# A change to a kernel

A Trainium2 kernel in raw Bass. Each change is traced through the code before it is run; then its result is given, and at the end why.

## The inputs

From the reference program:

~~~python
kernel_name = 'mk_xattn_ffn_d2_seqx_r4_88db03'
~~~

The reference program's inputs, by name, type and shape:

~~~text
x: float32 [8, 512, 256]
ctx_1024: float32 [8, 512, 256]
mask_BxS2_bf1: bool [8, 512]
L0_xattn_Wq: float32 [256, 256]
L0_xattn_bq: float32 [256]
L0_xattn_Wk: float32 [256, 256]
L0_xattn_bk: float32 [256]
L0_xattn_Wv: float32 [256, 256]
L0_xattn_bv: float32 [256]
L0_xattn_Wo: float32 [256, 256]
L0_xattn_bo: float32 [256]
L0_ffn_gate_w: float32 [16, 256]
L0_ffn_e_bias: float32 [16]
L0_ffn_gate_proj: float32 [16, 128, 256]
L0_ffn_up_proj: float32 [16, 128, 256]
L0_ffn_down_proj: float32 [16, 256, 128]
L0_ffn_shared_gate_w: float32 [128, 256]
L0_ffn_shared_up_w: float32 [128, 256]
L0_ffn_shared_down_w: float32 [256, 128]
L1_xattn_gm: float32 [256]
L1_xattn_bm: float32 [256]
L1_xattn_gl: float32 [256]
L1_xattn_bl: float32 [256]
L1_xattn_Wq: float32 [256, 1024]
L1_xattn_Wk: float32 [256, 1024]
L1_xattn_Wv: float32 [256, 1024]
L1_xattn_Wo: float32 [1024, 256]
L1_ffn_gate_w: float32 [8, 256]
L1_ffn_w_gate: float32 [8, 256, 352]
L1_ffn_w_up: float32 [8, 256, 352]
L1_ffn_w_down: float32 [8, 352, 256]
L1_ffn_sw_gate: float32 [256, 704]
L1_ffn_sw_up: float32 [256, 704]
L1_ffn_sw_down: float32 [704, 256]
~~~

## The kernel

This version passes the check below. Parts that the changes do not touch are left out, as marked.

~~~python
from contextlib import ExitStack
import concourse.bass as bass
from concourse import mybir
P = 128
B, S, D = 8, 512, 256
TPB = S // P
NT = B * TPB
DC = D // P
EPS = 1e-5
H0 = 16
HD0 = D // H0
STRIDE = 16
KPH = S // STRIDE
SCALE0 = HD0 ** -0.5
E0, G0, I0 = 16, 4, 128
PG0 = E0 // G0
TOPG0, TOPK0 = 2, 4
N0 = E0 + 1
H1, HD1 = 16, 64
INNER = H1 * HD1
KEYS = 2 * S
# ... lines 22 to 24 left out
NQUAD = H1 // 4
# ... lines 26 to 37 left out
HI, LO = 0, 1
PASSES = [(LO, HI), (HI, LO), (HI, HI)]
class Counted:
    def __init__(self, sem, base=0):
        self.sem, self.base, self.n = sem, base, 0
    def done(self, instruction, by=1):
# ... lines 44 to 48 left out
def scope(nc, ctx):
    def sb(name, shape, dt=F32):
        return ctx.enter_context(nc.sbuf_tensor(name, shape, dt))
    def ps(name, shape, dt=F32):
        return ctx.enter_context(nc.psum_tensor(name, shape, dt))
    taken = []
    def sem(name):
        taken.append(nc.alloc_semaphore(name=name))
        return taken[-1]
    def give_back():
        if taken:
            nc.clear_and_free_semaphores(taken)
            nc.all_engine_barrier()
    ctx.callback(give_back)
    return sb, ps, sem
def ln_sems(sem, tag):
    return {n: sem(f"{tag}_{n}") for n in ("stats", "cleared", "moments", "var", "sd", "rstd", "xhat")}
def ln_vector(dve, s, n, src, st, mv, ve, rs, dst):
    for t in range(TPB):
        dve.bn_stats(st[:, t, :], src(t)).then_inc(s["stats"], 1)
    dve.wait_ge(s["stats"], n * TPB + TPB)
    dve.memset(ve[:, :], 0.0).then_inc(s["cleared"], 1)
    for t in range(TPB):
        dve.bn_aggr(mv[:, t, :], st[:, t, :]).then_inc(s["moments"], 1)
    dve.wait_ge(s["moments"], n * TPB + TPB)
    dve.wait_ge(s["cleared"], n + 1)
    dve.tensor_scalar(ve[:, :], mv[:, :, 1], EPS, None, ALU.add).then_inc(s["var"], 1)
    dve.wait_ge(s["sd"], n + 1)
    dve.reciprocal(rs[:, :], ve[:, :]).then_inc(s["rstd"], 1)
    dve.wait_ge(s["rstd"], n + 1)
    for t in range(TPB):
        dve.tensor_scalar(dst(t), src(t), mv[:, t, 0:1], rs[:, t:t + 1], ALU.subtract,
                          ALU.mult).then_inc(s["xhat"], 1)
def ln_scalar(act, s, n, ve):
    act.wait_ge(s["var"], n + 1)
    act.activation(ve[:, :], ve[:, :], ACT.Sqrt).then_inc(s["sd"], 1)
# ... lines 85 to 92 left out
def layer0_attention(nc, io, res, ident):
    with ExitStack() as ctx:
        sb, ps, sem = scope(nc, ctx)
        xT = sb("a_xT", [P, DC, B * S])
        cT = sb("a_cT", [P, DC, B * S])
        with ExitStack() as inner:
            sb1, ps1, sem1 = scope(nc, inner)
            cin = sb1("a_cin", [P, 2, TPB, D])
            xh = sb1("a_xh", [P, 2, TPB, D])
            ahead = sb1("a_ahead", [P, 4])
# ... lines 103 to 111 left out
            x_turned, c_turned, x_out, c_out = (sem1(f"a_{n}") for n in ("x_turned", "c_turned", "x_out", "c_out"))
            with nc.Block() as block:
                @block.sync
                def _(sp):
                    def load(b, k):
                        sp.dma_start(res[:, bass.ds(b * TPB, TPB), :],
                                     io["x"][bass.ds(b, 1)].rearrange("b (t p) d -> p (b t) d", p=P)
                                     ).then_inc(x_in[k], 16)
                    def emit(b, i, k):
                        if not (isinstance(b, int) and b >= B - 2):
                            sp.wait_ge(ls["xhat"], TPB * (b + 1))
# ... lines 123 to 127 left out
                def _(pool):
                    with pool.Fori(0, B // 2) as i:
                        for k in range(2):
                            b = 2 * i + k
                            pool.wait_ge(c_out, b + 1)
                            for t in range(TPB):
                                hpt = P // KPH
# ... lines 135 to 139 left out
                def _(dve):
                    for k in range(2):
                        dve.memset(ahead[:, k:k + 1], 0.0).then_inc(x_out, 1)
# ... lines 143 to 146 left out
                    def emit(b, i, k):
# ... lines 148 to 150 left out
                        dve.tensor_copy(xT[:, :, bass.ds(b * S, S)], px[k][:, :, :]).then_inc(x_out, 1)
# ... lines 152 to 154 left out
                def _(act):
                    for k in range(2):
                        act.copy(ahead[:, 2 + k:3 + k], ident[:, 0:1]).then_inc(c_out, 1)
                    def emit(b, i, k):
# ... lines 159 to 161 left out
                        act.copy(cT[:, :, bass.ds(b * S, S)], pc[k][:, :, :]).then_inc(c_out, 1)
# ... lines 163 to 165 left out
                def _(pe):
                    with pe.Fori(0, B // 2) as i:
                        for k in range(2):
# ... lines 169 to 171 left out
                            for t in range(TPB):
                                for c in range(DC):
                                    last = pe.transpose(pc[k][:, c, t * P:(t + 1) * P],
                                                        cin[:, k, t, c * P:(c + 1) * P], ident[:, :])
                            last.then_inc(c_turned, 1)
                            pe.wait_ge(ls["xhat"], TPB * (b + 1))
                            pe.wait_ge(x_out, b + 1)
                            for t in range(TPB):
                                for c in range(DC):
                                    last = pe.transpose(px[k][:, c, t * P:(t + 1) * P],
                                                        xh[:, k, t, c * P:(c + 1) * P], ident[:, :])
                            last.then_inc(x_turned, 1)
        with ExitStack() as inner:
            sb2, ps2, sem2 = scope(nc, inner)
            w = {n: sb2(f"a_w{n}", [P, DC, D]) for n in "qkvo"}
            bias = {n: sb2(f"a_b{n}", [P, DC]) for n in "qkv"}
            bqs = sb2("a_bqs", [P, DC])
            bo = sb2("a_bo", [P, D])
            own = sb2("a_own", [P, S // 2])
            KT = sb2("a_KT", [P, 2, DC, S // 2])
            VT = sb2("a_VT", [P, DC, S // 2])
            QT = sb2("a_QT", [P, 2, DC, S])
            Vk = sb2("a_Vk", [P, 2, 4, P])
            sc = sb2("a_sc", [P, 2, S])
            pr = sb2("a_pr", [P, 2, S])
            mx = sb2("a_mx", [P, 2, H0])
            sm = sb2("a_sm", [P, 2, H0])
# ... lines 199 to 206 stand in the diff
            pQ = ps2("a_pQ", [P, DC, S])
            pS = ps2("a_pS", [P, 2, S])
            pT = ps2("a_pT", [P, 2, S])
            (w_in, own_ready, bqs_ready, k_done, k_ready, v_done, v_ready, vk_turned, vk_ready, q_done, q_ready,
             s_done, max_ready, shifted, exp_ready, sum_ready, rcp_ready, probs_ready, p_turned, p_ready, pv_done,
             o_ready, y_done, y_added, biased) = (sem2("a_" + n) for n in (
# ... lines 213 to 220 stand in the diff
                @block.sync
                def _(sp):
                    for n in "qkvo":
                        sp.dma_start(w[n][:, :, :], io[f"w{n}0"]).then_inc(w_in, 16)
# ... lines 225 to 232 stand in the diff
                    pool.wait_ge(own_ready, 1)
                    v = own[:, :].rearrange("p (h j) -> p h j", j=KPH)
                    pool.affine_select(out=v, in_=v, compare_op=ALU.is_ge, fill=0.0, base=0,
                                       pattern=[[-HD0, H0 // 2], [0, KPH]], channel_multiplier=1).then_inc(own_ready, 1)
                    pool.wait_ge(own_ready, 2)
                    pool.affine_select(out=v, in_=v, compare_op=ALU.is_ge, fill=0.0, base=HD0 - 1,
                                       pattern=[[HD0, H0 // 2], [0, KPH]], channel_multiplier=-1).then_inc(own_ready, 1)
                    pool.wait_ge(w_in, 128)
                    for b in range(B):
                        r = res[:, b * TPB:(b + 1) * TPB, :]
                        pool.tensor_tensor(r, r, bo[:, :].rearrange("p (o d) -> p o d", o=1).to_broadcast([P, TPB, D]),
                                           ALU.add).then_inc(biased, 1)
                    pool.dma_start(m8[:, :], io["mask"]).then_inc(m_in, 16)
                    pool.wait_ge(m_in, 16)
                    pool.memset(mrow[:, S:KEYS].bitcast(F32), 0.0).then_inc(m_ready, 1)
                    pool.tensor_scalar(mrow[:, 0:S].rearrange("b (h j) -> b j h", j=KPH),
                                       m8[:, :].rearrange("b (j h) -> b j h", h=STRIDE), -1.0, MASKED, ALU.add, ALU.mult
# ... lines 250 to 271 stand in the diff
                        if not known(b, 0):
                            if m == 0:
                                pe.wait_ge(k_ready, 2 * b)
                            else:
                                pe.wait_ge(vk_ready, b)
                        for c in range(DC):
                            for k in range(DC):
                                last = pe.matmul(pKV[:, m, c * 256:(c + 1) * 256],
                                                 w["kv"[m]][:, k, c * P:(c + 1) * P],
                                                 cT[:, k, bass.ds(b * S + c * 256, 256)],
                                                 start=(k == 0), stop=(k == DC - 1))
                        last.then_inc(done, 1)
                    def project_q(b):
                        if not known(b, 0, 1):
                            pe.wait_ge(o_ready, 2 * b - 2)
                        for c in range(DC):
                            for k in range(DC):
                                last = pe.matmul(pQ[:, c, :], w["q"][:, k, c * P:(c + 1) * P],
                                                 xT[:, k, bass.ds(b * S, S)], start=(k == 0), stop=(k == DC - 1))
                        last.then_inc(q_done, 1)
                    def turn_values(b):
                        pe.wait_ge(v_ready, 2 * b + 2)
                        for kc in range(4):
                            last = pe.transpose(pKV[:, 1, kc * P:(kc + 1) * P],
                                                VT[:, kc // 2, (kc % 2) * P:(kc % 2 + 1) * P], ident[:, :])
# ... lines 297 to 325 left out
                    def emit(b, i, k):
# ... lines 327 to 354 left out
                        for t in range(TPB):
# ... lines 356 to 359 left out
                            if t % 2:
                                last.then_inc(y_done, 1)
                    for_batches(pe, emit)
                @block.vector
                def _(dve):
# ... lines 365 to 378 left out
                    def shift(b, qt):
# ... lines 380 to 383 left out
                        dve.tensor_tensor(heads(sc[:, k, :]), heads(pS[:, k, :]), each(mx[:, k, :]),
                                          ALU.subtract).then_inc(shifted, 1)
# ... lines 386 to 396 left out
                    def add_results(b):
                        dve.wait_ge(biased, b + 1)
                        for m in range(2):
                            dve.wait_ge(y_done, 2 * b + m + 1)
# ... lines 401 to 427 left out
                def _(act):
# ... lines 429 to 436 left out
                    def values(b, k):
                        act.wait_ge(vk_turned, b + 1)
                        act.copy(Vk[:, k, :, :].rearrange("p a d -> p (a d)"), pKV[:, 1, :]).then_inc(vk_ready, 1)
# ... lines 440 to 442 left out
                    def turned(b, qt):
# ... lines 444 to 450 left out
                    def emit(b, i, k):
# ... lines 452 to 465 left out
                        for c in range(DC):
                            act.wait_ge(pv_done, 2 * b + c + 1)
                            act.copy(OT[:, c, :], pQ[:, c, :]).then_inc(o_ready, 1)
                    for_batches(act, emit)
def moe_routes(nc, io, res, ident, XH, Wt, tag, E, route, rows=None):
    with ExitStack() as ctx:
        sb, ps, sem = scope(nc, ctx)
# ... lines 473 to 479 left out
        ahead = sb(f"{tag}_ahead", [P, 4])
# ... lines 481 to 483 left out
        gate_in, turned, x_copied, hi_done, lo_done, logits_done, rows_done = (
            sem(f"{tag}_{n}") for n in ("gate_in", "turned", "x_copied", "hi_done", "lo_done", "logits_done",
                                        "rows_done"))
        r = route(nc, io, sb, sem, pl, Wt, logits_done, tag)
        with nc.Block() as block:
# ... lines 489 to 493 left out
            def _(dve):
                def emit(b, i, k):
                    if not (isinstance(b, int) and b < 2):
                        dve.wait_ge(turned, b - 1)
# ... lines 498 to 502 left out
            def _(pool):
                r["gpsimd_first"](pool)
                for k in range(2):
                    pool.memset(ahead[:, k:k + 1], 0.0).then_inc(lo_done, 1)
# ... lines 507 to 515 left out
            def _(act):
                for k in range(2):
                    act.copy(ahead[:, 2 + k:3 + k], ident[:, 0:1]).then_inc(x_copied, 1)
                def emit(b, i, k):
                    if not (isinstance(b, int) and b == B - 1):
                        ln_scalar(act, ls, b + 1, ve)
                    act.wait_ge(turned, b + 1)
                    if rows is not None:
                        act.copy(rows[:, bass.ds(b * TPB, TPB), :], xh[:, k, :, :]).then_inc(rows_done, 1)
                    act.wait_ge(lo_done, b + 1)
                    act.wait_ge(logits_done, b + 1)
                    act.copy(xs[:, k, :, :], px[k][:, :, :]).then_inc(x_copied, 1)
                    act.wait_ge(x_copied, b + 3)
                    act.copy(XH[:, HI, :, bass.ds(b * S, S)], xs[:, k, :, :]).then_inc(hi_done, 1)
# ... lines 530 to 533 left out
            def _(pe):
# ... lines 535 to 539 left out
                def turn(b, k):
                    pe.wait_ge(ls["xhat"], TPB * (b + 1))
# ... lines 542 to 546 left out
                    last.then_inc(turned, 1)
# ... lines 548 to 593 left out
def route0(nc, io, sb, sem, pl, Wt, logits_done, tag):
# ... lines 595 to 601 left out
    def sync(sp):
        sp.dma_start(ebias[:, :], io["ebias"].partition_broadcast(P)).then_inc(bias_in, 16)
    def gpsimd_first(pool):
        pass
# ... lines 606 to 608 left out
    def vector(dve):
# ... lines 610 to 612 left out
        n = c.done(dve.tensor_tensor(ch[:, :].rearrange("p (t e) -> p t e", e=E0),
                                     sg[:, :].rearrange("p (t e) -> p t e", e=E0), over(ebias[:, :], NT, "ahead"),
# ... lines 615 to 626 left out
        chosen(dve, c, ch[:, :], E0, TOPK0, beats, rank[:, :], sel[:, :])
        weigh(dve, c, sg[:, :], sel[:, :], E0, tot[:, :], Wt, 1)
    return {"sync": sync, "gpsimd_first": gpsimd_first, "scalar": scalar, "vector": vector}
class Nothing:
    def sync(self, sp, added, n):
        pass
    def gpsimd(self, pool, u):
        pass
    def vector(self, dve, u, added, n):
        pass
    def before_add(self, dve):
# ... lines 638 to 643 stand in the diff
    NF = len(fch)
    UPE = B * NF
    GU = 2 * DC * F
    whole = F // P
    nsplit = 2 if F % P else 1
    AHEAD = 2
    with ExitStack() as ctx:
        sb, ps, sem = scope(nc, ctx)
        raw_gu = sb(f"{tag}_raw_gu", [P, GU])
        raw_d = sb(f"{tag}_raw_d", [P, NF, D])
        Wgu = [sb(f"{tag}_Wgu{k}", [P, 2, GU], F32R) for k in range(2)]
        Wd = [sb(f"{tag}_Wd{k}", [P, 2, NF, D], F32R) for k in range(2)]
# ... lines 656 to 658 left out
        ahead = sb(f"{tag}_ahead", [P, 16])
        pG = [ps(f"{tag}_pG{k}", [P, S]) for k in range(2)]
        pU = [ps(f"{tag}_pU{k}", [P, S]) for k in range(2)]
        pY = [ps(f"{tag}_pY{k}", [P, TPB, D]) for k in range(2)]
        (raw_gu_in, raw_d_in, w_hi, w_lo, gu_done, silu_done, mult_done, hi_done, lo_done, d_done, added) = (
            sem(f"{tag}_{n}") for n in ("raw_gu_in", "raw_d_in", "w_hi", "w_lo", "gu_done", "silu_done",
                                        "mult_done", "hi_done", "lo_done", "d_done", "added"))
# ... lines 666 to 674 left out
        tail = NX % 2 or 2
        loops = (NX - tail) // 2
# ... lines 677 to 685 left out
        with nc.Block() as block:
            @block.sync
            def _(sp):
                def load(e, first=False):
                    if not first:
                        sp.wait_ge(w_lo, NW * e)
                    sp.dma_start(raw_gu[:, :], io[f"{source}_gu"][bass.ds(e + skip, 1)].rearrange("a p n -> (a p) n")
                                 ).then_inc(raw_gu_in, 16)
                    if whole:
                        sp.dma_start(raw_d[:, 0:whole, :],
                                     io[f"{source}_d"][bass.ds(e + skip, 1), 0:whole * P].rearrange(
                                         "a (f p) d -> p (a f) d", p=P)).then_inc(raw_d_in, 16)
                    if F % P:
                        sp.dma_start(raw_d[0:F % P, whole:whole + 1, :], io[f"{source}_d"][
                            bass.ds(e + skip, 1), whole * P:F].rearrange("a p d -> p a d")).then_inc(raw_d_in, 16)
# ... lines 701 to 708 left out
            def _(pe):
                def gate_up(e, j, u):
# ... lines 711 to 713 left out
                    if u == 0:
                        pe.wait_ge(w_lo, NW * e + 1)
# ... lines 716 to 725 left out
                def down(e, j, u):
# ... lines 727 to 729 left out
                    if u == 0:
                        pe.wait_ge(w_lo, NW * (e + 1))
                    pe.wait_ge(lo_done, U + 1 + AHEAD)
                    if f == 0:
                        pe.wait_ge(added, TPB * (e * B + n) + TPB)
                    for t in range(TPB):
                        for m, (hp, wp) in enumerate(PASSES):
# ... lines 737 to 742 left out
                for k in range(2):
                    pe.matmul(pY[k][:, 0, 0:P], ident[:, :], ident[:, :], start=True, stop=True).then_inc(d_done, 1)
# ... lines 745 to 752 left out
            def _(act):
                def split(e, j):
                    act.wait_ge(d_done, e * UPE - UPE + AHEAD if not isinstance(e, int) or e > 1 else AHEAD)
                    act.wait_ge(raw_gu_in, 16 * (e + 1))
                    for m, (out, raw) in enumerate(pieces(j)):
                        if m == 1:
                            act.wait_ge(raw_d_in, 16 * nsplit * (e + 1))
                        act.copy(out[:, HI, :], raw).then_inc(w_hi, 1)
                split(0, 0)
                def emit(e, j, u, last):
                    n, f = divmod(u, NF)
                    fw = fch[f][1]
                    U = e * UPE + u
                    act.wait_ge(gu_done, U + 1)
                    act.wait_ge(mult_done, U + 1)
                    act.activation(sl[0:fw, u % 2, :], pG[u % 2][0:fw, :], ACT.Silu).then_inc(silu_done, 1)
                    act.wait_ge(mult_done, U + 1 + AHEAD)
                    act.wait_ge(d_done, U + 1)
# ... lines 771 to 776 stand in the diff
                for k in range(AHEAD):
                    pool.memset(ahead[:, k:k + 1], 0.0).then_inc(lo_done, 1)
                def split(e, j):
                    for m, (out, raw) in enumerate(pieces(j)):
                        pool.wait_ge(w_hi, NW * e + m + 1)
                        pool.tensor_tensor(out[:, LO, :], raw, out[:, HI, :].bitcast(F32), ALU.subtract
                                           ).then_inc(w_lo, 1)
                split(0, 0)
                def emit(e, j, u, last):
                    n, f = divmod(u, NF)
# ... lines 787 to 789 left out
                    pool.tensor_tensor(hs[0:fw, u % 2, LO, :], hf[0:fw, u % 2, :],
                                       hs[0:fw, u % 2, HI, :].bitcast(F32), ALU.subtract).then_inc(lo_done, 1)
                    if u == 1 and not (isinstance(e, int) and e == NX - 1):
                        split(e + 1, (j + 1) % 2)
                    beside.gpsimd(pool, u)
                for_units(pool, emit)
                beside.at_end(pool)
            @block.vector
            def _(dve):
                for k in range(AHEAD):
                    dve.memset(ahead[:, 2 + k:3 + k], 0.0).then_inc(mult_done, 1)
                for k in range(2 * TPB):
                    dve.memset(ahead[:, 4 + k:5 + k], 0.0).then_inc(added, 1)
# ... lines 803 to 810 left out
                def add(e, n):
                    dve.wait_ge(d_done, e * UPE + NF * (n + 1) + AHEAD)
                    dve.wait_ge(added, TPB * (e * B + n) + 2 * TPB)
                    beside.before_add(dve)
                    for t in range(TPB):
                        tile = n * TPB + t
                        dve.scalar_tensor_tensor(res[:, tile, :], pY[n % 2][:, t, :],
                                                 Wt[:, tile, bass.ds(e + column, 1)], res[:, tile, :], ALU.mult,
                                                 ALU.add).then_inc(added, 1)
                mult(0, 0, 0)
                def emit(e, j, u, last):
                    if not last:
                        mult(*next_pair(e, j, u))
# ... lines 824 to 837 stand in the diff
    lg, sel, rank = (sb(f"{tag}_{n}", [P, NT * E1]) for n in ("lg", "sel", "rank"))
    beats = [sb(f"{tag}_beats{k}", [P, NT * E1]) for k in range(2)]
    tot = sb(f"{tag}_tot", [P, NT])
    shifted, exp_done, steps = (sem(f"{tag}_{n}") for n in ("shifted", "exp_done", "steps"))
    def sync(sp):
        sp.wait_ge(zeros_ready, 1)
        sp.dma_start(slots_dram.rearrange("(n p) d -> p n d", p=P),
                     zeros[:, :].rearrange("p (o d) -> p o d", o=1).to_broadcast([P, NBLK, D])
                     ).then_inc(slots_cleared, 16)
        sp.wait_ge(slots_cleared, 16)
# ... lines 848 to 852 left out
    def vector(dve):
# ... lines 854 to 858 left out
        dve.tensor_tensor(by_token, pl[:, :, :], over(tot[:, :], E1, "last"), ALU.subtract).then_inc(shifted, 1)
# ... lines 860 to 868 left out
        weigh(dve, c, lg[:, :], sel[:, :], E1, tot[:, :], Wt, NS1)
# ... lines 870 to 878 left out
def layer1_plan(nc, picked, Wt, slot, wk, bexp):
    TE = NT * E1
    with ExitStack() as ctx:
        sb, ps, sem = scope(nc, ctx)
# ... lines 883 to 931 left out
                step(dve.tensor_tensor(v3(place), v3(place), over(start[:, :], NT, "ahead"), ALU.add))
# ... lines 933 to 948 left out
class Dispatch(Nothing):
    def __init__(self, sem, rows, slot, xslots):
        self.rows, self.slot, self.xslots, self.sent = rows, slot, xslots, 0
        self.scattered = sem("s_scattered")
    def gpsimd(self, pool, u):
        for _ in range(min(3, NT * TOPK1 - self.sent)):
            t, k = divmod(self.sent, TOPK1)
            pool.indirect_dma_start(self.xslots, bass.IndirectOffsetOnAxis(self.slot[:, k, t:t + 1], 0),
                                    self.rows[:, t, :], None).then_inc(self.scattered, 16)
# ... lines 958 to 961 left out
class Combine(Nothing):
    NBUF = 12
    def __init__(self, sb, sem, res, slot, wk, yslots, out):
        self.out, self.stored = out, sem("g_stored")
        self.res, self.slot, self.wk, self.yslots = res, slot, wk, yslots
        self.asked = self.summed = 0
        self.got = sb("g_got", [P, self.NBUF, D])
        self.fetched = [sem(f"g_fetched{k}") for k in range(self.NBUF)]
        self.weighed = sem("g_weighed")
    def sync(self, sp, added, n):
        for b in range(B):
            sp.wait_ge(added, n + TPB * (b + 1))
            sp.wait_ge(self.weighed, TPB * TOPK1 * (b + 1))
            sp.dma_start(self.out[b].rearrange("(t p) d -> p t d", p=P), self.res[:, b * TPB:(b + 1) * TPB, :]
                         ).then_inc(self.stored, 16)
        sp.wait_ge(self.stored, 16 * B)
# ... lines 978 to 987 left out
    def vector(self, dve, u, added, n_added):
        if u:
            dve.wait_ge(added, n_added)
# ... lines 991 to 993 left out
    def add(self, dve, upto):
        while self.summed < upto:
# ... lines 996 to 1000 left out
            dve.scalar_tensor_tensor(self.res[:, t, :], self.got[:, n % self.NBUF, :], self.wk[:, k, t:t + 1],
                                     self.res[:, t, :], ALU.mult, ALU.add).then_inc(self.weighed, 1)
# ... lines 1003 to 1006 left out
def layer1_blocks(nc, io, ident, bexp, xslots, yslots):
    with ExitStack() as ctx:
        sb, ps, sem = scope(nc, ctx)
# ... lines 1010 to 1020 left out
        x_turned, x_ready, gu_done, silu_done, h_ready, h_turned, hT_ready, y_done, y_ready = (
# ... lines 1022 to 1039 left out
        with nc.Block() as block:
            @block.sync
            def _(sp):
                def load(j, k):
                    sp.dma_start(x[:, k, :], xslots[bass.ds(j * P, P), :]).then_inc(x_in[k], 16)
                load(0, 0)
                load(1, 1)
                def emit(j, i, k):
# ... lines 1048 to 1050 left out
                    if within(j, 2, NBLK + 1):
                        sp.wait_ge(y_ready, j - 1)
                        sp.dma_start(yslots[bass.ds(j * P - 2 * P, P), :], y[:, k, :]).then_inc(y_out[k], 16)
# ... lines 1054 to 1062 left out
            def _(pe):
# ... lines 1064 to 1071 left out
                def emit(j, i, k):
# ... lines 1073 to 1094 left out
                    if within(j, 2, NBLK + 1):
# ... lines 1096 to 1103 left out
                        last.then_inc(y_done, 1)
                for_blocks(pe, emit)
            @block.scalar
            def _(act):
# ... lines 1108 to 1112 left out
                def copy_x(j, k):
                    act.wait_ge(x_turned, j + 1)
                    act.copy(xT[:, k, :, :].rearrange("p c n -> p (c n)"), pX[:, :]).then_inc(x_ready, 1)
                copy_x(0, 0)
                def emit(j, i, k):
# ... lines 1118 to 1124 left out
                    if within(j, 2, NBLK + 1):
                        act.wait_ge(y_done, j - 1)
                        if within(j, 4, NBLK + 1):
                            act.wait_ge(y_out[k], 16 * i - 16)
                        act.copy(y[:, k, :], pY[:, :]).then_inc(y_ready, 1)
                for_blocks(act, emit)
            @block.vector
            def _(dve):
                def emit(j, i, k):
# ... lines 1134 to 1138 left out
                    if within(j, 1, NBLK):
                        dve.wait_ge(h_turned, j)
                        if within(j, 3, NBLK + 1):
                            dve.wait_ge(y_done, j - 2)
# ... lines 1143 to 1146 left out
def layer1_ffn(nc, io, res, ident):
    xslots = nc.dram_tensor("x_slots", (NBLK * P, D), F32, kind="Internal").ap()
    yslots = nc.dram_tensor("y_slots", (NBLK * P, D), F32, kind="Internal").ap()
    with ExitStack() as ctx:
        sb, ps, sem = scope(nc, ctx)
        Wt = sb("m1_Wt", [P, NT, E1 + NS1])
        XH = sb("m1_XH", [P, 2, DC, B * S], F32R)
        slot = sb("m1_slot", [P, TOPK1, NT], mybir.dt.uint32)
        wk = sb("m1_wk", [P, TOPK1, NT])
        bexp = sb("m1_bexp", [P, NBLK], mybir.dt.int32)
        with ExitStack() as inner:
            sb1, _, sem1 = scope(nc, inner)
            rows = sb1("m1_rows", [P, NT, D])
            picked = sb1("m1_picked", [P, NT * E1])
            moe_routes(nc, io, res, ident, XH, Wt, "m1", E1,
                       lambda *a: route1(*a, picked, xslots), rows)
            layer1_plan(nc, picked, Wt, slot, wk, bexp)
            moe_experts(nc, io, res, ident, XH, Wt, "ea", 1, F1, "e1", 0, E1, Dispatch(sem1, rows, slot, xslots))
# ... lines 1165 to 1207 stand in the diff
            def _(pool):
                def emit(b, i, k):
                    for m in range(2):
                        pool.wait_ge(y_hi, 2 * b + m + 1)
                        pool.tensor_tensor(ys[:, k, m, LO, :, :], yf[:, k, m, :, :],
                                           ys[:, k, m, HI, :, :].bitcast(F32), ALU.subtract).then_inc(y_lo, 1)
                for_batches(pool, emit)
            @block.scalar
            def _(act):
                def root(b):
                    act.wait_ge(var, 2 * b + 2)
                    act.activation(ve[:, :, :], ve[:, :, :], ACT.Sqrt).then_inc(sd, 1)
                def emit(b, i, k):
                    if isinstance(b, int) and b == 0:
                        root(0)
                        act.wait_ge(gb_in, 16)
# ... lines 1224 to 1227 left out
                    for m in range(2):
                        act.wait_ge(turned, 2 * b + m + 1)
                        for c in range(DC):
                            act.activation(yf[:, k, m, c, :], px[k][m][:, c, :], ACT.Identity,
                                           bias=gb[:, m, 1, c:c + 1], scale=gb[:, m, 0, c:c + 1]).then_inc(y_done, 1)
                        act.wait_ge(y_done, DC * (2 * b + m + 1))
                        act.copy(ys[:, k, m, HI, :, :], yf[:, k, m, :, :]).then_inc(y_hi, 1)
                for_batches(act, emit)
            @block.vector
            def _(dve):
                def normalise(b, i, k):
                    src = [lambda t: cin[:, k, t, :],
                           lambda t: res[:, bass.ds(b * TPB + t, 1), :].rearrange("p a d -> p (a d)")]
                    for m in (1, 0):
                        if m == 0:
                            dve.wait_ge(cin_s[k], 16 * TPB * (i + 1))
                        for t in range(TPB):
                            dve.bn_stats(st[:, m, t, :], src[m](t)).then_inc(stats, 1)
                    dve.wait_ge(stats, 2 * TPB * (b + 1))
                    dve.memset(rs[:, 0, 0:1], 0.0)
                    for m in range(2):
                        for t in range(TPB):
                            dve.bn_aggr(mv[:, m, t, :], st[:, m, t, :]).then_inc(moments, 1)
                    dve.wait_ge(moments, 2 * TPB * (b + 1))
                    dve.tensor_scalar(ve[:, 0, :], mv[:, 0, :, 1], EPS, None, ALU.add).then_inc(var, 1)
                    dve.tensor_scalar(ve[:, 1, :], mv[:, 1, :, 1], 1.0 + EPS, EPS * EPS, ALU.mult, ALU.add
                                      ).then_inc(var, 1)
                    dve.wait_ge(sd, b + 1)
                    dve.reciprocal(rs[:, :, :], ve[:, :, :]).then_inc(rstd, 1)
                    dve.wait_ge(rstd, b + 1)
                    if not (isinstance(b, int) and b < 2):
                        dve.wait_ge(turned, 2 * b - 2)
                    for m in range(2):
                        for t in range(TPB):
                            dve.tensor_scalar(xh[:, k, m, t, :], src[m](t), mv[:, m, t, 0:1], rs[:, m, t:t + 1],
                                              ALU.subtract, ALU.mult).then_inc(xhat, 1)
# ... lines 1264 to 1270 left out
            def _(pe):
                def emit(b, i, k):
                    pe.wait_ge(xhat, 2 * TPB * (b + 1))
                    if not (isinstance(i, int) and i == 0):
                        pe.wait_ge(y_done, 2 * DC * (b - 1))
                    for m in range(2):
# ... lines 1277 to 1280 left out
                        last.then_inc(turned, 1)
# ... lines 1282 to 1290 left out
class Step:
    def __init__(self, g, parity, by2, b=None, batch_half=None, off=None):
        self.g, self.parity, self.by2, self.b, self.batch_half, self.off = g, parity, by2, b, batch_half, off
NSTEP = B * NPAIR
def split(u):
    kind = u.rstrip("0123456789")
    return kind, int(u[len(kind):] or 0)
# ... lines 1298 to 1336 left out
        before = 0
    elif isinstance(st.g, int) and st.g == 0:
        before = 1
    elif isinstance(st.g, int) and st.g == NSTEP:
        before = 3 * NSTEP - 1
    else:
        before = 3 * st.g
# ... lines 1344 to 1361 left out
def layer1_pairs(nc, io, res, ident, kv_d, wsp, mb):
    with ExitStack() as ctx:
        sb, ps, sem = scope(nc, ctx)
        kv = sb("d_kv", [P, 2, DC, KEYS], F32R)
# ... lines 1366 to 1384 left out
        ahead = sb("d_ahead", [P, 8])
# ... lines 1386 to 1409 left out
        with nc.Block() as block:
            @block.sync
            def _(sp):
                sp.dma_start(kv[:, :, :, :].bitcast(F32), kv_d[0]).then_inc(kv_in, 16)
# ... lines 1414 to 1422 left out
                def emit(st):
                    j, gp, by2 = pair(st)
                    first = isinstance(st.g, int) and st.g == -1
                    if "KK" in (kind for kind, _ in order(st)):
# ... lines 1427 to 1434 left out
                        for h in range(2):
                            sp.dma_start(KM[j][h * HD1 + 1:h * HD1 + 2, :].bitcast(F32),
                                         mb[bass.ds(bb, 1), :]).then_inc(mask_in[j], 16)
# ... lines 1438 to 1457 left out
            def _(pe):
                pe.wait_ge(set_up, SET_UP)
                def emit(st):
# ... lines 1461 to 1502 left out
                    for what, n in order(st):
# ... lines 1504 to 1573 left out
                        elif what == "YY":
# ... lines 1575 to 1580 left out
                            last.then_inc(y_done, 1)
                for_steps(pe, emit)
            @block.scalar
            def _(act):
                act.copy(ahead[:, 2:3], ident[:, 0:1]).then_inc(o_copied, 1)
                act.copy(identr[:, :], ident[:, :]).then_inc(set_up, 1)
                def emit(st):
# ... lines 1588 to 1590 left out
                    for what, n in order(st):
# ... lines 1592 to 1609 left out
                        elif what == "M":
                            act.wait_ge(bank_done, use(st, what))
                            act.copy(QM[:, :], pm[:, :]).then_inc(bank_read, 1)
                        elif what == "den":
                            act.wait_ge(bank_done, use(st, what))
                            act.wait_ge(ot_done, st.g + 1)
                            act.copy(rb[:, :], pm[:, :]).then_inc(bank_read, 1)
# ... lines 1617 to 1623 left out
                        elif what == "O":
                            act.wait_ge(pv_done, NKT * st.g + NKT + PT)
                            act.wait_ge(ot_done, st.g + 1)
                            act.copy(osb[:, q, :], pO[:, :]).then_inc(o_copied, 1)
                for_steps(act, emit)
            @block.vector
            def _(dve):
                for k in range(2):
                    dve.memset(ahead[:, 3 + k:4 + k], 0.0).then_inc(ot_done, 1)
                dve.memset(ahead[:, 5:6], 0.0).then_inc(y_added, 1)
                def emit(st):
                    j, gp, by2 = pair(st)
                    q = st.parity
                    for what, n in order(st):
                        if what == "KK":
                            dve.wait_ge(k_hi, gp + 1)
                            dve.tensor_tensor(KL[j][:, :].rearrange("p (a n) -> p a n", a=2), slot(st, what)[:, :, :],
                                              KH[j][:, :].rearrange("p (a n) -> p a n", a=2).bitcast(F32),
                                              ALU.subtract).then_inc(k_lo, 1)
                        elif what == "Q":
                            dve.wait_ge(q_hi, gp + 1)
                            dve.scalar_tensor_tensor(QL[j][:, :], pm[:, :], SCALE1, QH[j][:, :].bitcast(F32), ALU.mult,
                                                     ALU.subtract).then_inc(bank_read, 1)
# ... lines 1647 to 1671 left out
                        elif what == "r":
                            if n == 0:
                                dve.wait_ge(bank_read, use(st, "den"))
                            quarter = slice(n * P, (n + 1) * P)
# ... lines 1676 to 1681 left out
                        elif what == "YY":
                            dve.wait_ge(y_done, st.g)
                            r = res[:, bass.ds(TPB * st.b, TPB), :].rearrange("p (a t) d -> p a (t d)", a=2)
# ... lines 1685 to 1687 left out
            def _(pool):
# ... lines 1689 to 1696 left out
                pool.memset(ahead[:, 6:7], 0.0).then_inc(pv_done, PT)
                pool.memset(ahead[:, 7:8], 0.0).then_inc(acc_done, 7)
                def emit(st):
                    if isinstance(st.g, int) and st.g in (-1, NSTEP):
                        return
                    q = st.parity
                    for s in range(1, NKT):
                        T = NKT * st.g + s
                        pool.wait_ge(exp_done, T + 1)
                        if s == 1:
                            if not (isinstance(st.g, int) and st.g < 2):
                                pool.wait_ge(bank_done, use(step_before(st), "den"))
                            a = pr[:, 0, :, :]
                        else:
                            pool.wait_ge(acc_done, 7 * st.g + s - 1 + 7)
# ... lines 1712 to 1722 stand in the diff
        res = sb("res", [P, NT, D])
        ident = sb("ident", [P, P])
        id_ready = sem("id_ready")
        with nc.Block() as block:
            @block.gpsimd
            def _(pool):
                pool.memset(ident[:, :], 0.0).then_inc(id_ready, 1)
                pool.wait_ge(id_ready, 1)
                pool.affine_select(out=ident[:, :], in_=ident[:, :], compare_op=ALU.not_equal, fill=1.0, base=0,
                                   pattern=[[-1, P]], channel_multiplier=1).then_inc(id_ready, 1)
        io["out"] = out
        io["w_split"] = nc.dram_tensor("w_split", (NQUAD, P, 2, 3, DC, 256), F32, kind="Internal").ap()
        io["mask_bias"] = nc.dram_tensor("mask_bias", (B, KEYS), F32, kind="Internal").ap()
        for phase in PHASES:
            phase(nc, io, res, ident)
def _rows(a):
    return a.reshape(-1, P, a.shape[-1]).transpose(1, 0, 2)
def _gate_up(np, parts):
    out = []
    for ws in parts:
# ... lines 1743 to 1745 left out
def _widths(w):
    return w.reshape(D, NS1, F1).transpose(1, 2, 0)
def laid_out(np, a):
    z = {"x": a["x"], "ctx": a["ctx_1024"]}
# ... lines 1750 to 1759 left out
    for n in "kvq":
        z[f"w{n}1"] = _rows(a[f"L1_xattn_W{n}"])
    z["wo1"] = _rows(a["L1_xattn_Wo"])
    z["gb1"] = np.stack([np.stack([a[f"L1_xattn_{p}{m}"].reshape(DC, P) for p in "gb"]) for m in "ml"]
# ... lines 1764 to 1772 left out
def kernel(**inputs):
# ... lines 1774 to 1778 left out
    arrays, io = {}, {}
    for name, a in laid_out(_np, {k: _np.asarray(v) for k, v in inputs.items()}).items():
        arrays[f"in_{name}_dram"] = a
        io[name] = nc.dram_tensor(f"in_{name}_dram", a.shape, _mybir.dt.from_np(a.dtype), kind="ExternalInput").ap()
# ... lines 1783 to 1786 left out
~~~

## The check

Each version is built for the chip and then run in the instruction-level simulator with its race detector on. The run must end, and the outputs must be finite and agree with the reference within bounds. A version can fail by a data race, a semaphore race, a deadlock, NaN or inf, wrong values, a read of memory that it has not written, or a refusal by the build. The simulator fills memory that was never written with NaN and refuses most reads of bytes that still belong to an earlier tile.

## Change 1, to the kernel above

~~~diff
--- before.py
+++ after.py
@@ -199,8 +199,6 @@
             rc = sb2("a_rc", [P, 2, H0])
             PT = sb2("a_PT", [P, 4, S])
             OT = sb2("a_OT", [P, DC, S])
-            wr = sb2("a_wraw", [P, 3, DC, INNER])
-            wq = sb2("a_wqs", [P, 2, 3, DC, 256], F32R)
             m8 = sb2("a_m8", [B, S], U8)
             mrow = sb2("a_mrow", [B, KEYS], F32R)
             pKV = ps2("a_pKV", [P, 2, S])
@@ -213,8 +211,8 @@
                  "w_in own_ready bqs_ready k_done k_ready v_done v_ready vk_turned vk_ready q_done q_ready s_done "
                  "max_ready shifted exp_ready sum_ready rcp_ready probs_ready p_turned p_ready pv_done o_ready "
                  "y_done y_added biased").split())
-            wr_in, m_in, m_ready, wq_hi, wq_lo, wq_out, m_out = (sem2("a_" + n) for n in (
-                "wr_in m_in m_ready wq_hi wq_lo wq_out m_out").split())
+            m_in, m_ready, m_out = (sem2("a_" + n) for n in (
+                "m_in m_ready m_out").split())
             def known(b, *values):
                 return isinstance(b, int) and b in values
             with nc.Block() as block:
@@ -225,8 +223,6 @@
                     for n in "qkv":
                         sp.dma_start(bias[n][:, :], io[f"b{n}0"]).then_inc(w_in, 16)
                     sp.dma_start(bo[:, :], io["bo0"].partition_broadcast(P)).then_inc(w_in, 16)
-                    for m, n in enumerate("kvq"):
-                        sp.dma_start(wr[:, m, :, :], io[f"w{n}1"]).then_inc(wr_in, 16)
                 @block.gpsimd
                 def _(pool):
                     pool.memset(own[:, :], 1.0).then_inc(own_ready, 1)
@@ -250,22 +246,7 @@
                                        ).then_inc(m_ready, 1)
                     pool.wait_ge(m_ready, 2)
                     pool.dma_start(io["mask_bias"], mrow[:, :].bitcast(F32)).then_inc(m_out, 16)
-                    pool.wait_ge(wr_in, 48)
-                    for q in range(NQUAD):
-                        hi = wq[:, HI, :, :, :].rearrange("p w c n -> p (w c) n")
-                        src = wr[:, :, :, q * 256:(q + 1) * 256].rearrange("p w c n -> p (w c) n")
-                        if q:
-                            pool.wait_ge(wq_out, 16 * q)
-                        pool.tensor_copy(hi, src).then_inc(wq_hi, 1)
-                        pool.wait_ge(wq_hi, q + 1)
-                        pool.tensor_tensor(wq[:, LO, :, :, :].rearrange("p w c n -> p (w c) n"), src, hi.bitcast(F32),
-                                           ALU.subtract).then_inc(wq_lo, 1)
-                        pool.wait_ge(wq_lo, q + 1)
-                        pool.dma_start(io["w_split"][q].rearrange("p a w c n -> p (a w c n)"),
-                                       wq[:, :, :, :, :].rearrange("p a w c n -> p (a w c n)").bitcast(F32)
-                                       ).then_inc(wq_out, 16)
                     pool.wait_ge(m_out, 16)
-                    pool.wait_ge(wq_out, 16 * NQUAD)
                 @block.tensor
                 def _(pe):
                     def project_kv(b, m, done):
@@ -638,6 +619,10 @@
         pass
     def at_end(self, pool):
         pass
+    def last_scalar(self, act, u):
+        pass
+    def last_vector(self, dve, u):
+        pass
 def moe_experts(nc, io, res, ident, XH, Wt, tag, NX, F, source=None, skip=0, column=0, beside=Nothing()):
     source = source or tag
     fch = [(f, min(P, F - f)) for f in range(0, F, P)]
@@ -771,6 +756,8 @@
                     act.copy(hs[0:fw, u % 2, HI, :], hf[0:fw, u % 2, :]).then_inc(hi_done, 1)
                     if u == 1 and not (isinstance(e, int) and e == NX - 1):
                         split(e + 1, (j + 1) % 2)
+                    if isinstance(e, int) and e == NX - 1:
+                        beside.last_scalar(act, u)
                 for_units(act, emit)
             @block.gpsimd
             def _(pool):
@@ -824,14 +811,57 @@
                     if u % NF == NF - 1:
                         add(e, u // NF)
                     beside.vector(dve, u, added, TPB * (e * B + (u + 1) // NF) + 2 * TPB)
+                    if isinstance(e, int) and e == NX - 1:
+                        beside.last_vector(dve, u)
                 for_units(dve, emit)
-def layer0_ffn(nc, io, res, ident):
+class Ahead(Nothing):
+    def __init__(self, nc, ctx, io):
+        sb, ps, sem = scope(nc, ctx)
+        self.io = io
+        self.cin = sb("c_cin", [P, 2, TPB, D])
+        self.gb = sb("c_gb", [P, 2, 2, DC])
+        self.raw = sb("w_raw", [P, 3, DC, INNER])
+        self.parts = sb("w_parts", [P, 2, 2, 3 * DC, 256], F32R)
+        self.cin_s = [sem(f"c_cin_in{k}") for k in range(2)]
+        self.gb_in, self.raw_in, self.hi, self.lo = (sem(n) for n in ("c_gb_in", "w_raw_in", "w_hi", "w_lo"))
+        self.out = [sem(f"w_out{k}") for k in range(2)]
+    def load(self, sp, b, k):
+        hpt = P // KPH
+        src = self.io["ctx"][bass.ds(b, 1)].rearrange("b (j h) d -> (b h) j d", h=STRIDE)
+        for t in range(TPB):
+            sp.dma_start(self.cin[:, k, t, :], src[t * hpt:(t + 1) * hpt]).then_inc(self.cin_s[k], 16)
+    def half(self, u):
+        q, rows = u // 2, slice(3 * (u % 2), 3 * (u % 2) + 3)
+        raw = self.raw[:, :, :, q * 256:(q + 1) * 256].rearrange("p w c n -> p (w c) n")[:, rows, :]
+        return q, raw, self.parts[:, q % 2, HI, rows, :], self.parts[:, q % 2, LO, rows, :]
+    def sync(self, sp, added, n):
+        for m, name in enumerate("kvq"):
+            sp.dma_start(self.raw[:, m, :, :], self.io[f"w{name}1"]).then_inc(self.raw_in, 16)
+        self.load(sp, 0, 0)
+        self.load(sp, 1, 1)
+        sp.dma_start(self.gb[:, :, :, :], self.io["gb1"]).then_inc(self.gb_in, 16)
+        for q in range(NQUAD):
+            sp.wait_ge(self.lo, 2 * q + 2)
+            sp.dma_start(self.io["w_split"][q].rearrange("p a w c n -> p a (w c) n"),
+                         self.parts[:, q % 2, :, :, :].bitcast(F32)).then_inc(self.out[q % 2], 16)
+    def last_scalar(self, act, u):
+        q, raw, hi, lo = self.half(u)
+        if u == 0:
+            act.wait_ge(self.raw_in, 48)
+        if q >= 2:
+            act.wait_ge(self.out[q % 2], 16)
+        act.copy(hi, raw).then_inc(self.hi, 1)
+    def last_vector(self, dve, u):
+        q, raw, hi, lo = self.half(u)
+        dve.wait_ge(self.hi, u + 1)
+        dve.tensor_tensor(lo, raw, hi.bitcast(F32), ALU.subtract).then_inc(self.lo, 1)
+def layer0_ffn(nc, io, res, ident, ahead):
     with ExitStack() as ctx:
         sb, ps, sem = scope(nc, ctx)
         Wt = sb("m0_Wt", [P, NT, N0])
         XH = sb("m0_XH", [P, 2, DC, B * S], F32R)
         moe_routes(nc, io, res, ident, XH, Wt, "m0", E0, route0)
-        moe_experts(nc, io, res, ident, XH, Wt, "e0", N0, I0)
+        moe_experts(nc, io, res, ident, XH, Wt, "e0", N0, I0, beside=ahead)
 def route1(nc, io, sb, sem, pl, Wt, logits_done, tag, picked, slots_dram):
     zeros = sb(f"{tag}_zeros", [P, D])
     zeros_ready, slots_cleared = sem(f"{tag}_zeros_ready"), sem(f"{tag}_slots_cleared")
@@ -1165,43 +1195,36 @@
         layer1_blocks(nc, io, ident, bexp, xslots, yslots)
         moe_experts(nc, io, res, ident, XH, Wt, "eb", 1, F1, "e1", 1, E1 + 1,
                     Combine(sb, sem, res, slot, wk, yslots, io["out"]))
-def layer1_keys_in(nc, io, res, ident, kv):
+def layer1_keys_in(nc, io, res, ident, kv, ahead):
     with ExitStack() as ctx:
         sb, ps, sem = scope(nc, ctx)
-        cin = sb("c_cin", [P, 2, TPB, D])
+        cin, gb = ahead.cin, ahead.gb
         xh = sb("c_xh", [P, 2, 2, TPB, D])
         st = sb("c_st", [P, 2, TPB, 6])
         mv = sb("c_mv", [P, 2, TPB, 2])
         ve = sb("c_ve", [P, 2, TPB])
         rs = sb("c_rs", [P, 2, TPB])
-        gb = sb("c_gb", [P, 2, 2, DC])
         yf = sb("c_yf", [P, 2, 2, DC, S])
         ys = sb("c_ys", [P, 2, 2, 2, DC, S], F32R)
         px = [[ps(f"c_px{k}{m}", [P, DC, S]) for m in range(2)] for k in range(2)]
-        gb_in, stats, moments, var, sd, rstd, xhat, turned, y_done, y_hi, y_lo = (sem("c_" + n) for n in (
-            "gb_in stats moments var sd rstd xhat turned y_done y_hi y_lo").split())
-        cin_s = [sem(f"c_cin_in{k}") for k in range(2)]
+        cin_s, gb_in = ahead.cin_s, ahead.gb_in
+        stats, moments, var, sd, rstd, xhat, turned, y_done, y_hi, y_lo = (sem("c_" + n) for n in (
+            "stats moments var sd rstd xhat turned y_done y_hi y_lo").split())
         kv_out = [sem(f"c_kv_out{k}") for k in range(2)]
         with nc.Block() as block:
             @block.sync
             def _(sp):
-                def load(b, k):
-                    hpt = P // KPH
-                    src = io["ctx"][bass.ds(b, 1)].rearrange("b (j h) d -> (b h) j d", h=STRIDE)
-                    for t in range(TPB):
-                        sp.dma_start(cin[:, k, t, :], src[t * hpt:(t + 1) * hpt]).then_inc(cin_s[k], 16)
-                load(0, 0)
-                load(1, 1)
-                sp.dma_start(gb[:, :, :, :], io["gb1"]).then_inc(gb_in, 16)
                 def emit(b, i, k):
                     if not (isinstance(b, int) and b >= B - 2):
                         sp.wait_ge(xhat, 2 * TPB * (b + 1))
-                        load(b + 2, k)
+                        ahead.load(sp, b + 2, k)
                     for m in range(2):
                         sp.wait_ge(y_lo, 2 * b + m + 1)
                         sp.dma_start(kv[bass.ds(b, 1), :, :, :, m * S:(m + 1) * S].rearrange(
                             "b p a c n -> p (b a) c n"), ys[:, k, m, :, :, :].bitcast(F32)).then_inc(kv_out[k], 16)
                 for_batches(sp, emit)
+                for k in range(2):
+                    sp.wait_ge(ahead.out[k], 16 * (NQUAD // 2))
                 for k in range(2):
                     sp.wait_ge(kv_out[k], 32 * (B // 2))
             @block.gpsimd
@@ -1712,11 +1735,14 @@
                             a = acc[:, q, :, :]
                         pool.tensor_tensor(acc[:, q, :, :], a, pr[:, s % PT, :, :], ALU.add).then_inc(acc_done, 1)
                 for_steps(pool, emit)
-def layer1_attention(nc, io, res, ident):
+def middle(nc, io, res, ident):
     kv = nc.dram_tensor("kv_split", (B, P, 2, DC, KEYS), F32, kind="Internal").ap()
-    layer1_keys_in(nc, io, res, ident, kv)
+    with ExitStack() as ctx:
+        ahead = Ahead(nc, ctx, io)
+        layer0_ffn(nc, io, res, ident, ahead)
+        layer1_keys_in(nc, io, res, ident, kv, ahead)
     layer1_pairs(nc, io, res, ident, kv, io["w_split"], io["mask_bias"])
-PHASES = [layer0_attention, layer0_ffn, layer1_attention, layer1_ffn]
+PHASES = [layer0_attention, middle, layer1_ffn]
 def network(nc, io, out):
     with ExitStack() as ctx:
         sb, ps, sem = scope(nc, ctx)
~~~

### Trace

1. The diff, hunk by hunk.
- Attention scope: `a_wraw`, `a_wqs` and the semaphores `wr_in`, `wq_hi`, `wq_lo`, `wq_out` go. So do the SP loads of `wk1`, `wv1`, `wq1` and the Pool loop that split them into `w_split`.
- `Nothing` gains `last_scalar` and `last_vector`. `moe_experts` calls them on ACT and DVE when `e` is the int `NX - 1`.
- New class `Ahead`: buffers `c_cin`, `c_gb`, `w_raw`, `w_parts`; 8 semaphores; a `sync` that loads and stores.
- `layer0_ffn` passes `beside=ahead`. `layer1_keys_in` takes `cin`, `gb`, `cin_s`, `gb_in` from it and waits on `ahead.out`.
- `middle` replaces two phases.

2. Removed block. The waits that leave are `wr_in` 48, the `wq_*` waits and the final `wq_out` 16·NQUAD. They guarded only `wr`, `wq` and `w_split`. The mask path keeps `m_in`, `m_ready` and `pool.wait_ge(m_out, 16)`, so `mask_bias` still lands before the block ends. The only printed reader of `w_split` is `layer1_pairs`, through `wsp`, which runs after `layer1_keys_in`.

3. Space during the experts, per partition.
- Ahead: cin 8192, gb 32, raw 24576, parts 2·2·6·256·4 = 24576; sum 57376.
- `res` and `ident` 33280; `Wt` 2176; `XH` 65536.
- Experts with F=128, NF=1: raw_gu 2048, raw_d 1024, Wgu 8192, Wd 4096, ahead 64. The `sl`, `hf`, `hs` lines are left out; from their indexing they come to about 16384.
- Total about 190176 against about 208 KiB usable, as the Trainium skill's SBUF size table gives. More than 20 KiB remains.
- Routing has about 54 KiB left beside Ahead, `res` and `XH`. Its buffers are partly left out; the visible ones (`xh`, `xs`, a handful of NT·16 arrays of 2 KiB) are well below that.
- `layer1_keys_in`: 90656 + xh 16384 + yf 16384 + ys 32768 + small, near 157 KB.

4. Do the hooks fire exactly eight times? NX=17, so `tail = NX % 2 or 2` is 1 and `loops` is 8. The expert 16 runs outside the loop. Is its `e` an int? `for_units` is left out, but the existing guard `not (isinstance(e, int) and e == NX - 1)` must fire there, or expert 17 would be split from a load never made. UPE = B·NF = 8, so u runs 0..7. `half` gives q = 0,0,1,1,2,2,3,3, and NQUAD = 16//4 = 4. All six (w c) rows of all four quads are covered. For "ea" and "eb" the base class supplies no-op hooks.

5. Shapes. `raw[:, :, :, q*256:(q+1)*256]` is [128,3,2,256]. The w step is 2048 elements and the c step 1024, so (w c) merges to 6; three rows give [128,3,256]. `parts[:, q%2, HI, rows, :]` matches. The store source [128,2,6,256] is a, (w c), n; the target "p a w c n -> p a (w c) n" has the same order with HI=0. Values land where the old store put them.

6. Operand legality. ACT writes F32R from F32, as `act.copy(out[:, HI, :], raw)` does for expert weights. DVE subtracts `hi.bitcast(F32)` from raw into F32R, as in the "KK" branch. All are in SBUF, starting at partition 0, so two DVE inputs share a quadrant.

7. Reads before writes: raw. The three loads put 48 on `raw_in`; ACT waits for 48 at u=0, the full count, so all three have landed. DVE reads raw only after `dve.wait_ge(self.hi, u + 1)`, which follows ACT's wait. `gb` and `cin` are read in `layer1_keys_in` after `gb_in` 16 and `cin_s[k]` 16·TPB·(i+1); the first loads put 64 on each of the two. No byte is read unwritten.

8. Reuse of the two `parts` slots. At u=0,1 quad 0 goes to slot 0; u=2,3 quad 1 to slot 1. SP waits lo ≥ 2, stores quad 0 on `out[0]`; lo ≥ 4, quad 1 on `out[1]`. At u=4 ACT waits `out[0]` ≥ 16 before overwriting HI in slot 0. DVE overwrites LO only after hi ≥ 5, which ACT reaches after that wait. So the DMA's read is ordered before both writes. u=6 does the same with `out[1]`.

9. Could quad 2's increments satisfy the wait for 16 on `out[0]`? Quad 2's DMA needs lo ≥ 6, hence hi ≥ 6, hence ACT's u=5 copy, which follows both waits of ACT on `out[0]`. At most one DMA is in flight per semaphore, so the shared-semaphore hazard does not arise. `hi` and `lo` each have a single incrementing engine.

10. Deadlock on the last expert. DVE `emit(u)` runs mult(u+1), then add(u), then `last_vector(u)`. mult(u+1) needs silu(u+1), which ACT issues after `last_scalar(u)`. `last_scalar(u)` itself waits only on raw and `out`. At u=4 it needs quad 0 stored, so lo ≥ 2 from DVE's emit(1). ACT at u=4 has passed `mult_done ≥ U + 3`, meaning mult(4), issued in DVE's emit(3), after emit(1). At u=6 it needs lo ≥ 4 from emit(3), and mult(6) comes in emit(5). No cycle. At u=7 DVE skips mult, and hi 8 comes from ACT alone.

11. PE side: `down` for unit U needs added ≥ 4U+4, that is add(U−2), given the 8 seeded increments. DVE's wait on hi(u) needs ACT's d_done ≥ U+1, so down(U−2), which needs add(U−4). Those are all earlier than DVE's position.

12. Where does SP call `beside.sync`? The lines are left out. `Combine.sync` waits on `added`, which needs the weight loads first, so the call must follow the loads in that use. With the same position here, the last `load` waits `w_lo` of expert 15, which does not depend on Ahead. SP then blocks on lo with nothing else owed to the experts.

13. Crossing phases. The stores of quads 2 and 3 may still be in flight when the expert block ends. Their source `w_parts` and semaphores belong to `middle`'s stack and survive. SP waits `ahead.out[k]` for 16·2 = 32 in `layer1_keys_in`, before its block ends, so `layer1_pairs` reads finished data. `cin_s` reaches 256 with DVE waiting for it; hi 8, lo 8, raw 48 and gb 16 are all met by waits before the clear at the end of `middle`'s stack.

14. Reload of `cin`: `ahead.load(sp, b + 2, k)` still follows `xhat ≥ 2*TPB*(b+1)`, so the readers of slot k are done.

15. Names: "w_hi" in Ahead differs from "e0_w_hi"; `c_cin` and `c_gb` are no longer allocated in `layer1_keys_in`. Methods and attributes of `Ahead` do not collide.

16. Weighing. The riskiest access is the overwrite of `w_parts` at u=4 while quad 0's store may be reading it; `act.wait_ge(self.out[q % 2], 16)` closes it, and `hi` carries that order to DVE. No fault is found; the residue is the unseen space in routing and the unseen call site of `sync`. The version should pass.

Verdict before the run: it passes the check (chance of passing: 88 in 100).

### Result

The version passed the check. It also gave the right result on a Trainium2 chip.

## Why change 1 passed

A near version failed with a semaphore race:

~~~text
SemaphoreRace: SP (I-2609) increments semaphore 107:w_out from 16 to 32 and is not ordered after Activation (I-3624)'s wait for it >= 16, which can be met by SP (I-2607) (incremented it to 16) and also by this update: on hardware the wait may pass after either.
~~~

From that version to this one:

~~~diff
--- before.py
+++ after.py
@@ -824,6 +824,6 @@
         self.parts = sb("w_parts", [P, 2, 2, 3 * DC, 256], F32R)
         self.cin_s = [sem(f"c_cin_in{k}") for k in range(2)]
-        self.gb_in, self.raw_in, self.hi, self.lo, self.out = (sem(n) for n in (
-            "c_gb_in", "w_raw_in", "w_hi", "w_lo", "w_out"))
+        self.gb_in, self.raw_in, self.hi, self.lo = (sem(n) for n in ("c_gb_in", "w_raw_in", "w_hi", "w_lo"))
+        self.out = [sem(f"w_out{k}") for k in range(2)]
     def load(self, sp, b, k):
         hpt = P // KPH
@@ -844,5 +844,5 @@
             sp.wait_ge(self.lo, 2 * q + 2)
             sp.dma_start(self.io["w_split"][q].rearrange("p a w c n -> p a (w c) n"),
-                         self.parts[:, q % 2, :, :, :].bitcast(F32)).then_inc(self.out, 16)
+                         self.parts[:, q % 2, :, :, :].bitcast(F32)).then_inc(self.out[q % 2], 16)
     def last_scalar(self, act, u):
         q, raw, hi, lo = self.half(u)
@@ -850,5 +850,5 @@
             act.wait_ge(self.raw_in, 48)
         if q >= 2:
-            act.wait_ge(self.out, 16 * (q - 1))
+            act.wait_ge(self.out[q % 2], 16)
         act.copy(hi, raw).then_inc(self.hi, 1)
     def last_vector(self, dve, u):
@@ -1224,5 +1224,6 @@
                             "b p a c n -> p (b a) c n"), ys[:, k, m, :, :, :].bitcast(F32)).then_inc(kv_out[k], 16)
                 for_batches(sp, emit)
-                sp.wait_ge(ahead.out, 16 * NQUAD)
+                for k in range(2):
+                    sp.wait_ge(ahead.out[k], 16 * (NQUAD // 2))
                 for k in range(2):
                     sp.wait_ge(kv_out[k], 32 * (B // 2))
~~~

The change could most easily have broken where ACT refills a half of `w_parts` while the earlier store of that half may still be reading it. At u=4 and u=5 ACT writes quad 2 into slot 0. What keeps this right is `act.wait_ge(self.out[q % 2], 16)` on a semaphore that serves that slot alone.

Quad 0 gives `out[0]` its first 16. The next 16 comes from quad 2, whose store waits for `lo` of 6. That needs `hi` of 6, so ACT's copy at u=5, which follows both ACT waits on `out[0]`. Slot 1 repeats this with quads 1 and 3. DVE's writes of the LO half inherit the order through `hi`.

The near version counted all stores on one `out`, with `act.wait_ge(self.out, 16 * (q - 1))`, which is 16 for quad 2. Quad 1's store needs only `lo` of 4, which arrives without ACT's wait at u=4. Its increment from 16 to 32 is the SP I-2609 of the message, ordered neither after ACT's wait for 16 nor after quad 0's increment, which that wait counts.

The deciding rule is in the message: the wait may pass after either update. The Trainium skill's DMA page agrees: with two transfers in flight on one semaphore, a count can fill before the first has fully landed, so each slot needs its own. A refill over a store still reading was not run.

The trace in hindsight. The forecast was right. Steps 8 and 9 decided it: step 9 asked whether quad 2's increments could meet the wait on `out[0]` and closed it through `lo`, `hi` and the u=5 copy, the kind of question that the near version failed, there with quad 1's increment. Step 12 guessed where SP calls `beside.sync`; step 4 inferred the int `e` from an existing guard because `for_units` is left out; step 3 took the sizes of `sl`, `hf` and `hs` from their indexing and left the routing space partly open. The pass settles that the build found space and that the last expert ends without a hang.

To carry over. When DMA stores are moved beside other work and alternate over two buffers, check for each wait before a refill whether the other buffer's store can raise the same semaphore while ordered neither after that wait nor after the increments that it counts; one semaphore per buffer closes it when the next store on it depends on that wait or on those increments.
